# A change to a kernel

A Trainium2 kernel in raw Bass. Each change is traced through the code before it is run; then its result is given, and at the end why.

## The inputs

From the reference program:

~~~python
kernel_name = 'mk_conv_preact_d1_conv_nchw256_54c41c'
_drawn_inputs = setup_inputs
def setup_inputs(seed: int = 0):
    np.random.seed(seed)
    _w = jnp.asarray
    def _rec_inputs():
        import jax
        import jax.numpy as jnp
        _gk = jax.random.key(seed)
        x = -0.0003957 + 1 * jax.random.normal(jax.random.fold_in(_gk, 1), (64, 256, 28, 28), jnp.float32)
        return x
    x = _rec_inputs()
    def _L0_conv_setup():
        import jax, jax.numpy as jnp
        import numpy as np
        from jax import lax
        K = 8
        SCALE = 100.0
        @jax.custom_vjp
        def bin_w(x):
            return jnp.sign(x)
        def _bin_w_fwd(x):
            return (jnp.sign(x), None)
        def _bin_w_bwd(_, g):
            return (g,)
        bin_w.defvjp(_bin_w_fwd, _bin_w_bwd)
        @jax.custom_vjp
        def bin_a(x):
            return jnp.sign(x)
        def _bin_a_fwd(x):
            return (jnp.sign(x), x)
        def _bin_a_bwd(x, g):
            return (g * jnp.clip(2.0 - jnp.abs(2.0 * x), 0.0, None),)
        bin_a.defvjp(_bin_a_fwd, _bin_a_bwd)
        @jax.custom_vjp
        def sdp(m, z, rv):
            return (rv @ z)[0] + m
        def _sdp_fwd(m, z, rv):
            return ((rv @ z)[0] + m, rv)
        def _sdp_bwd(rv, g):
            grad_m = g
            grad_z = rv.T @ g[None, :] * np.sqrt(SCALE)
            return (grad_m, grad_z, jnp.zeros_like(rv))
        sdp.defvjp(_sdp_fwd, _sdp_bwd)
        def _forward(x, M, Z, alpha, rv):
            N = M.size
            m = M.reshape(N)
            z = Z.reshape(K, N)
            A = m * m + jnp.sum(z * z, axis=0) / SCALE
            inv = lax.rsqrt(A)
            m_used = m + lax.stop_gradient(m * inv - m)
            z_used = z + lax.stop_gradient(z * inv - z)
            w = sdp(m_used, z_used, rv)
            bw = bin_w(w).reshape(M.shape)
            ba = bin_a(x)
            out = lax.conv_general_dilated(ba, bw, window_strides=(1, 1), padding=((1, 1), (1, 1)), dimension_numbers=('NCHW', 'OIHW', 'NCHW'))
            return out * alpha
        key = jax.random.key(seed)
        k1, k2, k3, k4, k5 = jax.random.split(key, 5)
        x = jax.random.normal(k1, (64, 256, 28, 28), dtype=jnp.float32)
        M = jax.random.normal(k2, (256, 256, 3, 3), dtype=jnp.float32)
        Z = jax.random.normal(k3, (8, 256, 256, 3, 3), dtype=jnp.float32)
        alpha = jax.random.uniform(k4, (256, 1, 1), dtype=jnp.float32)
        rv = jax.random.normal(k5, (1, 8), dtype=jnp.float32) * np.float32(1.0 / np.sqrt(SCALE))
        return {'x': x, 'M': M, 'Z': Z, 'alpha': alpha, 'rv': rv}
    _L0_conv_all = _L0_conv_setup()
    _L0_conv_in = {k: v for k, v in _L0_conv_all.items() if k in ('M', 'Z', 'alpha', 'rv', )}
    del _L0_conv_all
    return {
        "x": x,
        "L0_conv_M": _L0_conv_in["M"],
        "L0_conv_Z": _L0_conv_in["Z"],
        "L0_conv_alpha": _L0_conv_in["alpha"],
        "L0_conv_rv": _L0_conv_in["rv"],
    }
def setup_inputs(seed=0):
    import zlib
    import numpy as np
    out = dict(_drawn_inputs(seed))
    spreads = {}
    factors = {}
    for name, (base, spread) in spreads.items():
        noise = np.random.default_rng([zlib.crc32(name.encode()), seed]).standard_normal(out[name].shape)
        drawn = base * np.exp(spread * noise) if base else spread * noise
        out[name] = jnp.asarray(drawn.astype(out[name].dtype))
    for name, factor in factors.items():
        out[name] = (out[name] * factor).astype(out[name].dtype)
    return out
~~~

## The kernel

This version passes the check below. Parts that the changes do not touch are left out, as marked.

~~~python
from contextlib import ExitStack
import concourse.bass as bass
from concourse import mybir
P = 128
ALU = mybir.AluOpType
ACT = mybir.ActivationFunctionType
BF16 = mybir.dt.bfloat16
F32 = mybir.dt.float32
F32R = mybir.dt.float32r
I32 = mybir.dt.int32
I16 = mybir.dt.int16
U16 = mybir.dt.uint16
# ... lines 13 to 17 left out
TRI = 3
BODY = 4
TOP_ROWS = 17
SPLIT = 14
# ... lines 22 to 31 stand in the diff
    HALVES = C // P
    assert H == W and HALVES == 2 and CO == C and CI == C and KH == 3 and KW == 3
# ... lines 34 to 41 left out
    TILES = TRI + 2
# ... lines 43 to 48 left out
    SLOTS = TRI * BODY
    SIGNS = (H + 2) * PITCH + 2
    TAPS = KH * KW
    CB = 32
    CW = CB * TAPS
    UNITS = HALVES * CI // CB
    LOADS = UNITS // 2
    PARTS = P // CB
    GROUP_UNITS = UNITS // HALVES
# ... lines 58 to 76 stand in the diff
    out_v = out.rearrange("n (h p) a b -> n p h (a b)", p=P)
    z_v = Z.rearrange("(q k) (h j o) i a b -> q h o k j (i a b)", k=KQ, j=KQ, o=QUAD)
    m_v = M.rearrange("o i a b -> o (i a b)")
    alpha_v = alpha.rearrange("(h p) a b -> h p (a b)", p=P)
    with ExitStack() as ctx:
        def sb(name, shape, dt):
            return ctx.enter_context(nc.sbuf_tensor(name, shape, dt))
        def psum(name, shape, dt):
            return ctx.enter_context(nc.psum_tensor(name, shape, dt))
        def sem(name):
            return ctx.enter_context(nc.semaphore(name))
        x_flat = sb("x_sb", [P, X_FLOATS], F32)
# ... lines 89 to 95 stand in the diff
        rv_sb = sb("rv_sb", [P, K], F32)
        alpha_sb = sb("alpha_sb", [P, HALVES], F32)
        ident = sb("ident", [P, 3, P], BF16)
        one = sb("one", [P, P], F32)
        hundredth = sb("hundredth", [P, QUAD], F32)
        select = sb("select", [P, KQ, QUAD], F32)
        mix = sb("mix", [P, K // KQ, QUAD], F32)
        unread = sb("unread", [P, 2, PIX], BF16)
        bn = sb("bn", [P, TRI, 4, 6], F32)
        chan = sb("chan", [P, BODY, BLOCK // 4, 4], F32)
        grp = sb("grp", [P, BODY + TRI, BLOCK // 4, 4], F32)
        by_value = sb("by_value", [P, 2, BLOCK], F32)
# ... lines 108 to 110 left out
        var = sb("var", [P, BODY, TRI, 2], F32)
        var_eps = sb("var_eps", [P, BODY, TRI, 2], F32)
        rstd = sb("rstd", [P, BODY, TRI, 2], F32)
        shift = sb("shift", [P, BODY, TRI, 2], F32)
# ... lines 115 to 122 stand in the diff
        w_sign = low_flat[:, 2 * QR * CW:2 * QR * CW + HALVES * PARTS * CW].bitcast(BF16).rearrange(
# ... lines 124 to 135 stand in the diff
        borders_zero = sem("borders_zero")
        mix_step = sem("mix_step")
        z_squares_done = sem("z_squares_done")
# ... lines 139 to 144 stand in the diff
        w_done = sem("w_done")
        w_sign_done = sem("w_sign_done")
        taps_done = sem("taps_done")
        act_wts_done = sem("act_wts_done")
        dve_wts_done = sem("dve_wts_done")
        act_sums_done = sem("act_sums_done")
        dve_sums_done = sem("dve_sums_done")
        bn_step = sem("bn_step")
        grp_step = sem("grp_step")
        grp_done = sem("grp_done")
        var_step = sem("var_step")
        var_done = sem("var_done")
        rstd_done = sem("rstd_done")
        shift_done = sem("shift_done")
        signs_done = sem("signs_done")
        first_done = sem("first_done")
        rest_done = sem("rest_done")
        part_done = sem("part_done")
        whole_done = sem("whole_done")
# ... lines 164 to 176 stand in the diff
        def bodies(eng, body):
            body(0, BODY, True, False)
# ... lines 179 to 189 left out
        END, ONE = BODY, BODY + 1
        FIRST = tuple(TILES + i for i in range(2 * TRI))
        LAST = tuple((END, b) for b in FIRST) + ((ONE, TILES), (ONE, TILES + 1))
        BEFORE = (TRIPLES - 1) * TRI * HALVES
        def first_tile(k):
            return 0 if isinstance(k, int) and k <= 0 else k * TILES + 1
        LAST_TILE = first_tile(TRIPLES - 1)
        def bank(b):
            return (b + 1) % TILES
# ... lines 199 to 215 left out
        block = ctx.enter_context(nc.Block())
        @block.sync
        def _(sp):
            def load_weights(c):
                b, h = divmod(c, HALVES)
# ... lines 221 to 234 stand in the diff
                sp.dma_start(x_sb[:, slot_of(t, j)], x_v[r * SLOTS + TRI * t + j]).then_inc(x_loaded[slot_of(t, j)], 16)
            def store(r, t, j):
                sp.wait_ge(out_done, (r * SLOTS + TRI * t + j + 1) * HALVES)
# ... lines 238 to 250 stand in the diff
                    store(r, t, 0)
                    store(r, t, 1)
                    if width(t + BODY, last) > 0:
                        load(r, t + BODY, 0, first)
# ... lines 255 to 262 left out
            for j in range(TRI):
                sp.wait_ge(out_done, BEFORE + (j + 1) * HALVES)
                store_rows(END, j, 0, H)
            sp.wait_ge(rows_done, HALVES)
            store_rows(ONE, 0, 0, H // 2)
            sp.wait_ge(out_done, N * HALVES)
            store_rows(ONE, 0, H // 2, H)
            for n in range(SLOTS):
# ... lines 271 to 318 stand in the diff
                for t in range(KW):
                    tap = ROW_ORDER[g] * KW + t
                    o = taps_ps[n][:, t * P:(t + 1) * P]
                    if h == 0:
                        pe.matmul(o, v[:, tap, :], ident[:, 0], start=t == 0, stop=False, skip_group_check=True)
                    else:
                        pe.matmul(o, v[:, tap, :], ident[:, 1], start=False, stop=False, skip_group_check=True)
                        mm = pe.matmul(o, v[:, tap, :], ident[:, 2], start=False, stop=True, skip_group_check=True)
                if h == 1:
                    mm.then_inc(taps_done, 1)
            def pack_early(n):
                pe.wait_ge(w_sign_done, GROUP_UNITS)
                if n == 1:
                    pe.wait_ge(dve_wts_done, 1)
# ... lines 333 to 336 left out
            def products(t, b, at, n0, n1):
                for n in range(n0, n1):
# ... lines 339 to 346 left out
                    mm = pe.matmul(sums_of_tile(b, at, skip, drop), wts[:, ch, kh * KW + kw], e, start=n == 0,
                                   stop=n == PRODUCTS - 1, skip_group_check=True)
                return mm
            def first_products(t, b, at, images, number, begun=0):
                need(pe, low_done, number - TILES + 1)
                if begun < TAPS:
                    pe.wait_ge(signs_done, images * HALVES - 1)
                    products(t, b, at, begun, TAPS)
                pe.wait_ge(signs_done, images * HALVES)
                products(t, b, at, TAPS, SPLIT).then_inc(first_done, 1)
            def rest_products(t, b, at, number):
                pe.wait_ge(part_done, number + 1)
# ... lines 359 to 387 stand in the diff
            for n in range(TAP_ROUNDS, HALVES * TAP_ROUNDS):
                pack(n, 1)
            products(0, FIRST[1], 1, 0, TAPS)
# ... lines 391 to 415 left out
            for i, (t, b) in enumerate(LAST):
                images = N if t == ONE else N - TRI + (b - TILES) // 2
                first_products(t, b, bank(i), images, LAST_TILE + i)
                t, b = LAST[i - 1] if i > 0 else (END - 1, TILES - 1)
                rest_products(t, b, bank(i - 1), LAST_TILE + i - 1)
            rest_products(ONE, TILES + 1, bank(len(LAST) - 1), LAST_TILE + len(LAST) - 1)
        @block.scalar
        def _(act):
# ... lines 424 to 444 stand in the diff
                ch, slot = divmod(b * 2 + c % 2, PARTS)
                nc.scalar.activation(w_sign[:, ch, h, slot * CW:(slot + 1) * CW], w[:, c % QR],
                                     ACT.Sign).then_inc(w_sign_done, 1)
            def copy_taps(n):
                ch, g = divmod(n, TAP_ROUNDS)
                act.wait_ge(taps_done, n + 1)
                nt = TAPS // TAP_ROUNDS
                g = ROW_ORDER[g]
                nc.scalar.activation(wts[:, ch, g * nt:(g + 1) * nt].rearrange("p t o -> p (t o)"),
# ... lines 454 to 460 stand in the diff
                nc.scalar.activation(unread[:, 1], x0, ACT.Square, scale=1.0 / W,
                                     accum_out=chan[:, t % BODY, j, 1:2]).then_inc(act_sums_done, 1)
            def deviation(g, t, j0, j1):
                act.wait_ge(var_done, g + 1)
                nc.scalar.activation(rstd[:, t % BODY, j0:j1], var_eps[:, t % BODY, j0:j1],
                                     ACT.Abs_reciprocal_sqrt).then_inc(rstd_done, 1)
            def half_signs(k, g, t, j, h):
                act.wait_ge(shift_done, g + 1)
                need(act, rest_done, first_tile(k - 1))
# ... lines 470 to 474 left out
            def image_signs(k, g, t, j):
                for h in range(HALVES):
                    half_signs(k, g, t, j, h)
            def fraction(b, at, number):
                act.wait_ge(first_done, number + 1)
# ... lines 480 to 548 stand in the diff
            bodies(act, body)
            for i, (t, b) in enumerate(LAST):
                fraction(b, bank(i), LAST_TILE + i)
# ... lines 552 to 556 left out
        def _(pool):
# ... lines 558 to 580 left out
            def variance(g, t, j0, j1, spot=None):
                pool.wait_ge(grp_done, g + 1)
                v = slice(j0, j1)
                spot = t % BODY if spot is None else spot
                mean = grp[:, spot, v, 0:4:2]
                nc.gpsimd.tensor_tensor(mean_sq[:, t % BODY, v], mean, mean, ALU.mult).then_inc(var_step, 1)
# ... lines 587 to 598 left out
        def _(dve):
            dve.wait_ge(consts_loaded, 16 * (1 + HALVES))
            dve.wait_ge(const_step, 1 + KQ)
            for kq in range(K // KQ):
                nc.vector.tensor_scalar(mix[:, kq], select[:, 0], rv_sb[:, kq * KQ:kq * KQ + 1], None,
                                        ALU.mult).then_inc(mix_step, 1)
            for k in range(1, KQ):
                for kq in range(K // KQ):
                    dve.wait_ge(mix_step, (k - 1) * (K // KQ) + kq + 1)
# ... lines 608 to 638 stand in the diff
                dve.wait_ge(taps_done, n + 1)
                nt = TAPS // TAP_ROUNDS
# ... lines 641 to 646 stand in the diff
                    h, a = divmod(q, 2)
                    nc.vector.bn_stats(bn[:, i % TRI, q],
                                       x_sb[:, i, h, a * HALF_PIX:(a + 1) * HALF_PIX]).then_inc(bn_step, 1)
# ... lines 650 to 684 stand in the diff
            def group_add(g, t):
                dve.wait_ge(grp_step, g * 3 + 1)
                nc.vector.reduce_sum(group_sum[:, t % 2], by_value[:, t % 2].rearrange("p (g c) -> p g c", c=CPG),
                                     axis=mybir.AxisListType.X).then_inc(grp_step, 1)
            def group_scale(g, t):
                dve.wait_ge(grp_step, g * 3 + 2)
                nc.vector.tensor_scalar(group_mean[:, t % 2], group_sum[:, t % 2], 1.0 / CPG, None,
                                        ALU.mult).then_inc(grp_step, 1)
            def group_back(g, t, spot=None):
                spot = t % BODY if spot is None else spot
                dve.wait_ge(grp_step, g * 3 + 3)
                nc.vector.transpose(grp[:, spot].rearrange("p (g c) k -> p g (c k)", c=CPG // 4),
                                    group_mean[:, t % 2].unsqueeze(2).to_broadcast([P, BLOCK // CPG, CPG])
                                    ).then_inc(grp_done, 1)
            def negative_mean(g, t, j0, j1, spot=None):
                spot = t % BODY if spot is None else spot
                dve.wait_ge(rstd_done, g + 1)
                nc.vector.scalar_tensor_tensor(out=shift[:, t % BODY, j0:j1], in0=grp[:, spot, j0:j1, 0:4:2],
                                               scalar=-1.0, in1=rstd[:, t % BODY, j0:j1], op0=ALU.mult,
                                               op1=ALU.mult).then_inc(shift_done, 1)
            def high(v):
                return v.bitcast(I16)[..., 1::2]
            def high_sum(k, t, b, at, number):
# ... lines 708 to 710 left out
                nc.vector.scalar_tensor_tensor(out=image_tile(whole[:, t % 2], b),
                                               in0=flat_tile(conv_ps[at][:, 0:columns(b)], b),
                                               scalar=FRACTION / PACK, in1=flat_tile(fractions, b), op0=ALU.mult,
                                               op1=ALU.add).then_inc(whole_done, 1)
            def low_sum(k, t, b, at, number):
                dve.wait_ge(whole_done, number + 1)
                nc.vector.scalar_tensor_tensor(out=image_tile(low[:, t % 2], b),
                                               in0=image_tile(high(whole[:, t % 2]), b), scalar=-float(PACK),
                                               in1=flat_tile(conv_ps[at][:, 0:columns(b)], b), op0=ALU.mult,
                                               op1=ALU.add).then_inc(low_done, 1)
            def tile_sums(k, t, b, at, number):
                high_sum(k, t, b, at, number)
                low_sum(k, t, b, at, number)
            def outputs(t, j, tiles, done, r0=0, r1=H):
                dve.wait_ge(low_done, tiles)
                for h, v in ((1, high(whole[:, t % 2, j])), (0, low[:, t % 2, j])):
                    v = v.rearrange("p (a b) -> p a b", b=PITCH)[:, r0:r1, 0:W]
                    o = x_sb[:, slot_of(t, j), h].rearrange("p (a b) -> p a b", b=W)[:, r0:r1]
                    ins = nc.vector.scalar_tensor_tensor(out=o, in0=v, scalar=alpha_sb[:, h:h + 1], in1=o, op0=ALU.mult,
                                                         op1=ALU.add)
                    if done is not None:
                        ins.then_inc(done, 1)
            def group_steps(g, t, images, spot):
                group_turn(g, t, images)
# ... lines 735 to 785 stand in the diff
                bounded(2, 0, 2, TRI)
                low_sum(0, 0, FIRST[0], 0, 0)
# ... lines 788 to 794 stand in the diff
                low_sum(0, 0, FIRST[3], 3, 3)
                negative_mean(TRI, 1, 0, TRI)
                for j in range(TRI):
                    sums(0, 2, j, lambda: None)
            def body(r, count, first, last):
                for t in range(count):
                    k = r * BODY + t
                    if first and t == 0:
                        first_triple()
# ... lines 804 to 810 stand in the diff
                        if b == turn + 1:
                            group_back(k + 3, t + 1)
                        if b >= 2 and b - 2 < later and b > 2:
                            sums(r, t + STAT_LEAD, b - 2, lambda: tile_sums(k, t, b - 2, bank(b - 2), start + b - 2))
# ... lines 815 to 823 left out
                        if b == turn:
                            group_add(k + 3, t + 1)
# ... lines 826 to 832 stand in the diff
            tile_sums(TRIPLES - 2, END - 1, TRI, bank(TRI), LAST_TILE - 2)
            group_add(TRIPLES + 2, ONE)
            group_scale(TRIPLES + 2, ONE)
            tile_sums(TRIPLES - 2, END - 1, TRI + 1, bank(TRI + 1), LAST_TILE - 1)
# ... lines 837 to 868 left out
~~~

## The check

Each version is built for the chip and then run in the instruction-level simulator with its race detector on. The run must end, and the outputs must be finite and agree with the reference within bounds. A version can fail by a data race, a semaphore race, a deadlock, NaN or inf, wrong values, a read of memory that it has not written, or a refusal by the build. The simulator fills memory that was never written with NaN and refuses most reads of bytes that still belong to an earlier tile.

## Change 1, to the kernel above

~~~diff
--- before.py
+++ after.py
@@ -22,10 +22,9 @@
 STAT_LEAD = 2
 OWN_SLOTS = 4
 ZR = 3
-SQ = 2
-MQ = 4
+MR = 2
 QR = 4
-ACT_DRAWS = 6
+ACT_DRAWS = 3
 def conv_preact(nc, x, M, Z, alpha, rv, out):
     N, C, H, W = x.shape
     K, CO, CI, KH, KW = Z.shape
@@ -58,19 +57,15 @@
     CPG = C // GROUPS
     BLOCK = 32
     assert BLOCK % CPG == 0 and TRI * 4 <= BLOCK
-    INV_LAG = 2
-    SIGN_LAG = 3
-    BUILD_AT = GROUP_UNITS + SIGN_LAG
+    BUILD_AT = GROUP_UNITS // 2
     TAP_ROUNDS = 3
     QUAD = 32
     ROW_ORDER = (1, 0, 2)
     KQ = P // QUAD
     assert K // KQ == 2 and TAPS == 9
     CONST_STEPS = 2 * 4 + 3 + 1 + 1 + KQ
-    TWIN = UNITS - 2
-    Z_DMAS = 16 * (K // KQ * KQ + 1)
+    DONE_EARLY = UNITS - 2
     PRODUCTS = HALVES * TAPS
-    EARLY = TRI
     Z_FLOATS = ZR * K * 2 * CW
     X_FLOATS = max(SLOTS * HALVES * PIX, OWN_SLOTS * HALVES * PIX + Z_FLOATS)
     x_v = x.rearrange("n (h p) a b -> n p h (a b)", p=P)
@@ -89,7 +84,7 @@
         signs = sb("signs", [P, 2 * TRI, HALVES, SIGNS], F32R)
         wts = sb("wts", [P, HALVES, TAPS, P], F32R)
         m_sb = sb("m_sb", [P, ZR, 2 * CW], F32)
-        m_sq = sb("m_sq", [P, MQ, CW], F32)
+        m_sq = sb("m_sq", [P, MR, 2 * CW], F32)
         part = sb("part", [P, TILES, 512], I32)
         whole = sb("whole", [P, 2, TRI, SPAN], I32)
         low = sb("low", [P, 2, TRI, SPAN], F32)
@@ -115,8 +110,8 @@
         x_sb = x_flat[:, 0:SLOTS * HALVES * PIX].rearrange("p (s h f) -> p s h f", h=HALVES, f=PIX)
         z_sb = x_flat[:, OWN_SLOTS * HALVES * PIX:OWN_SLOTS * HALVES * PIX + Z_FLOATS].rearrange(
             "p (r q j f) -> p r q j f", r=ZR, q=K // KQ, j=KQ)
-        z_sq = whole[:].bitcast(F32).rearrange("p r t f -> p (r t f)")[:, 0:SQ * K * CW].rearrange(
-            "p (r k f) -> p r k f", r=SQ, k=K)
+        z_sq = whole[:].bitcast(F32).rearrange("p r t f -> p (r t f)")[:, 0:2 * K * CW].rearrange(
+            "p (k f) -> p k f", k=K)
         low_flat = low[:].rearrange("p r t f -> p (r t f)")
         inv = low_flat[:, 0:QR * CW].rearrange("p (r f) -> p r f", r=QR)
         w = low_flat[:, QR * CW:2 * QR * CW].rearrange("p (r f) -> p r f", r=QR)
@@ -124,12 +119,11 @@
             "p (c h f) -> p c h f", c=HALVES, h=HALVES)
         conv_ps = [psum(f"conv_ps{i}", [P, 512], F32) for i in range(TILES)]
         wt_ps = [psum(f"wt_ps{i}", [P, 512], F32) for i in range(3)]
-        a_ps = conv_ps[3:5]
-        q_ps = [conv_ps[2], wt_ps[0], wt_ps[1]]
-        taps_ps = [wt_ps[2], wt_ps[2], wt_ps[2], wt_ps[2], wt_ps[0], a_ps[0]]
+        q_ps = [conv_ps[2], conv_ps[3], conv_ps[4], wt_ps[0]]
+        a_ps = wt_ps[1:3]
+        taps_ps = [conv_ps[1], conv_ps[1], conv_ps[1], conv_ps[2], conv_ps[3], wt_ps[1]]
         consts_loaded = sem("consts_loaded")
-        z_loaded = [sem(f"z_loaded{i}") for i in range(ZR)]
-        last_loaded = sem("last_loaded")
+        part_loaded = [[sem(f"part_loaded{p}_{i}") for i in range(ZR)] for p in range(K // KQ)]
         x_loaded = [sem(f"x_loaded{i}") for i in range(SLOTS)]
         stored = [sem(f"stored{i}") for i in range(SLOTS)]
         const_step = sem("const_step")
@@ -139,6 +133,7 @@
         dve_squares_done = sem("dve_squares_done")
         m_squares_done = sem("m_squares_done")
         q_done = sem("q_done")
+        a_first_done = sem("a_first_done")
         a_done = sem("a_done")
         a_full = sem("a_full")
         inv_done = sem("inv_done")
@@ -164,13 +159,13 @@
         low_done = sem("low_done")
         out_done = sem("out_done")
         rows_done = sem("rows_done")
-        def loaded_unit(c):
-            return z_loaded[c // 2 % ZR], Z_DMAS * (c // 2 // ZR + 1)
-        def loaded_part(p):
-            return (last_loaded, 16 * KQ) if p == 1 else (z_loaded[(LOADS - 1) % ZR],
-                                                          Z_DMAS * ((LOADS - 1) // ZR) + 16 * (KQ + 1))
-        def part_number(c, p):
-            return c + 2 * p + 1
+        def loaded(c, p):
+            return part_loaded[p][c % ZR], 16 * (KQ + 1 - p) * (c // ZR + 1)
+        def part_number(c, p, u=0):
+            return 2 * c + p + 1 + (u if c == LOADS - 1 and p == 1 else 0)
+        ALONE = (0, 1, 5)
+        def alone(n):
+            return len([i for i in ALONE if i < n]) if isinstance(n, int) else len(ALONE)
         def need(eng, s, value):
             if not (isinstance(value, int) and value <= 0):
                 eng.wait_ge(s, value)
@@ -221,14 +216,15 @@
                 need(sp, q_done, 2 * (c - ZR + 1))
                 need(sp, z_squares_done, 2 * (c - ZR + 1))
                 need(sp, dve_squares_done, 2 * (c - ZR + 1))
-                need(sp, m_squares_done, 2 * (c - ZR + 1))
+                need(sp, m_squares_done, c - ZR + 1)
                 cols = slice(b * 2 * CW, (b + 1) * 2 * CW)
                 for kq in range(K // KQ):
-                    loaded = last_loaded if c == LOADS - 1 and kq == 1 else z_loaded[c % ZR]
                     for j in range(KQ):
-                        sp.dma_start(z_sb[:, c % ZR, kq, j], z_v[kq, h, :, :, j, cols]).then_inc(loaded, 16)
+                        sp.dma_start(z_sb[:, c % ZR, kq, j], z_v[kq, h, :, :, j, cols]
+                                     ).then_inc(part_loaded[kq][c % ZR], 16)
                     if kq == 0:
-                        sp.dma_start(m_sb[:, c % ZR], m_v[h * P:(h + 1) * P, cols]).then_inc(loaded, 16)
+                        sp.dma_start(m_sb[:, c % ZR], m_v[h * P:(h + 1) * P, cols]
+                                     ).then_inc(part_loaded[kq][c % ZR], 16)
             def load(r, t, j, first):
                 if not (first and laps(t, j) == 0):
                     sp.wait_ge(stored[slot_of(t, j)], (r + laps(t, j)) * 16)
@@ -238,13 +234,13 @@
                 sp.dma_start(out_v[r * SLOTS + TRI * t + j], x_sb[:, slot_of(t, j)]).then_inc(stored[slot_of(t, j)], 16)
             for c in range(LOADS):
                 load_weights(c)
-                if c == LOADS - 6:
+                if c == 1:
                     load(0, 0, 0, True)
             for i in range(1, SLOTS):
                 if i == OWN_SLOTS:
                     sp.wait_ge(q_done, UNITS)
-                    sp.wait_ge(z_squares_done, part_number(UNITS - 1, 1))
-                    sp.wait_ge(dve_squares_done, part_number(UNITS - 1, 1))
+                    sp.wait_ge(z_squares_done, part_number(LOADS - 1, 1, 1))
+                    sp.wait_ge(dve_squares_done, part_number(LOADS - 1, 1, 1))
                 load(0, i // TRI, i % TRI, True)
             def body(r, count, first, last):
                 for t in range(count):
@@ -271,48 +267,37 @@
                 sp.wait_ge(stored[n], 16 * (len(range(n, N, SLOTS)) + (1 if n == slot_of(ONE, 0) else 0)))
         @block.tensor
         def _(pe):
-            def q_sums(c, kq):
-                cols = slice(c % 2 * CW, (c % 2 + 1) * CW)
-                for j in range(KQ):
-                    mm = pe.matmul(q_ps[c % 3][j * QUAD:(j + 1) * QUAD, 0:CW], mix[:, kq],
-                                   z_sb[:, c // 2 % ZR, kq, j, cols], start=kq == 0, stop=kq == K // KQ - 1)
-                if kq == 0:
+            def q_sums(c, p):
+                pe.wait_ge(*loaded(c, p))
+                for u in range(2):
+                    unit, cols = 2 * c + u, slice(u * CW, (u + 1) * CW)
+                    if p == 0:
+                        need(pe, w_done, unit - 3)
                     for j in range(KQ):
-                        pe.matmul(q_ps[c % 3][j * QUAD:(j + 1) * QUAD, 0:CW], one[:, j * QUAD:(j + 1) * QUAD],
-                                  m_sb[:, c // 2 % ZR, cols], start=False, stop=False)
-                return mm
-            def unit_q(c):
-                pe.wait_ge(*loaded_unit(c))
-                need(pe, w_done, c - 2)
-                q_sums(c, 0)
-                q_sums(c, 1).then_inc(q_done, 1)
-            def first_q(c):
-                pe.wait_ge(*loaded_part(0))
-                need(pe, w_done, c - 2)
-                q_sums(c, 0)
-            def second_q(c):
-                pe.wait_ge(*loaded_part(1))
-                q_sums(c, 1).then_inc(q_done, 1)
-            def a_sums(c, kq):
-                for j in range(KQ):
-                    mm = pe.matmul(a_ps[c % 2][j * QUAD:(j + 1) * QUAD, 0:CW], hundredth[:],
-                                   z_sq[:, c % SQ, kq * KQ + j], start=kq == 0, stop=kq == K // KQ - 1)
-                return mm
-            def unit_a(c):
-                pe.wait_ge(z_squares_done, c + 1)
-                pe.wait_ge(dve_squares_done, c + 1)
-                need(pe, a_full, c - 1)
-                a_sums(c, 0)
-                a_sums(c, 1).then_inc(a_done, 1)
-            def first_a(c):
-                pe.wait_ge(z_squares_done, part_number(c, 0))
-                pe.wait_ge(dve_squares_done, part_number(c, 0))
-                need(pe, a_full, c - 1)
-                a_sums(c, 0)
-            def second_a(c):
-                pe.wait_ge(z_squares_done, part_number(c, 1))
-                pe.wait_ge(dve_squares_done, part_number(c, 1))
-                a_sums(c, 1).then_inc(a_done, 1)
+                        mm = pe.matmul(q_ps[unit % 4][j * QUAD:(j + 1) * QUAD, 0:CW], mix[:, p],
+                                       z_sb[:, c % ZR, p, j, cols], start=p == 0, stop=p == 1)
+                    if p == 1:
+                        mm.then_inc(q_done, 1)
+                if p == 0:
+                    for u in range(2):
+                        for j in range(KQ):
+                            pe.matmul(q_ps[(2 * c + u) % 4][j * QUAD:(j + 1) * QUAD, 0:CW],
+                                      one[:, j * QUAD:(j + 1) * QUAD], m_sb[:, c % ZR, u * CW:(u + 1) * CW],
+                                      start=False, stop=False)
+            def a_sums(c, p):
+                for u in range(2):
+                    unit = 2 * c + u
+                    pe.wait_ge(z_squares_done, part_number(c, p, u))
+                    pe.wait_ge(dve_squares_done, part_number(c, p, u))
+                    if p == 0:
+                        need(pe, a_full, unit - 1)
+                    for j in range(KQ):
+                        mm = pe.matmul(a_ps[u][j * QUAD:(j + 1) * QUAD, 0:CW], hundredth[:],
+                                       z_sq[:, p * KQ + j, u * CW:(u + 1) * CW], start=p == 0, stop=p == 1)
+                    if p == 1:
+                        mm.then_inc(a_done, 1)
+                    elif u == 1:
+                        mm.then_inc(a_first_done, 1)
             def pack(n, h):
                 ch, g = divmod(n, TAP_ROUNDS)
                 v = w_sign[:, ch, h].rearrange("p (i t) -> p t i", t=TAPS)
@@ -359,29 +344,20 @@
                 products(t, b, at, SPLIT, PRODUCTS).then_inc(rest_done, 1)
             pe.wait_ge(const_step, CONST_STEPS)
             pe.wait_ge(mix_step, K)
-            for c in range(TWIN):
-                unit_q(c)
-                if c >= 1:
-                    unit_a(c - 1)
+            for c in range(LOADS):
+                for p in range(K // KQ):
+                    q_sums(c, p)
+                    a_sums(c, p)
                 if BUILD_AT <= c < BUILD_AT + TAP_ROUNDS:
                     pack_early(c - BUILD_AT)
-            first_q(TWIN)
-            unit_a(TWIN - 1)
-            first_q(TWIN + 1)
-            first_a(TWIN)
-            first_a(TWIN + 1)
-            second_q(TWIN)
-            second_q(TWIN + 1)
-            second_a(TWIN)
-            second_a(TWIN + 1)
-            pe.wait_ge(dve_wts_done, 2)
-            pe.wait_ge(w_sign_done, TWIN)
+            pe.wait_ge(w_done, DONE_EARLY)
+            pe.wait_ge(w_sign_done, DONE_EARLY)
             pack(TAP_ROUNDS, 0)
-            pe.wait_ge(w_done, TWIN)
             pack(TAP_ROUNDS + 1, 0)
-            pe.wait_ge(a_full, TWIN + 1)
+            pe.wait_ge(a_full, UNITS - 1)
             pack(TAP_ROUNDS + 2, 0)
             pe.wait_ge(act_wts_done, 1)
+            pe.wait_ge(dve_wts_done, 2)
             pe.wait_ge(signs_done, 1)
             products(0, FIRST[0], 0, 0, TAPS)
             pe.wait_ge(w_sign_done, UNITS)
@@ -424,21 +400,19 @@
             act.dma_start(rv_sb[:], rv.to_broadcast([P, K])).then_inc(consts_loaded, 16)
             for h in range(HALVES):
                 act.dma_start(alpha_sb[:, h:h + 1], alpha_v[h]).then_inc(consts_loaded, 16)
-            def squares(c, k0, k1):
-                z = z_sb[:, c // 2 % ZR].rearrange("p q j f -> p (q j) f")[:, k0:k1, c % 2 * CW:(c % 2 + 1) * CW]
-                nc.scalar.activation(z_sq[:, c % SQ, k0:k1], z, ACT.Square).then_inc(z_squares_done, 1)
-            def unit_squares(c):
-                act.wait_ge(*loaded_unit(c))
-                need(act, a_done, c - SQ + 1)
-                squares(c, 0, ACT_DRAWS)
-            def part_squares(c, p):
-                act.wait_ge(*loaded_part(p))
-                need(act, a_done, c - SQ + 1)
-                squares(c, p * KQ, (p + 1) * KQ - 1)
+            def part_squares(c, p, c0=0, c1=2 * CW):
+                act.wait_ge(*loaded(c, p))
+                if p == 0:
+                    need(act, a_first_done, c)
+                else:
+                    need(act, a_done, 2 * c)
+                nc.scalar.activation(z_sq[:, p * KQ:p * KQ + ACT_DRAWS, c0:c1], z_sb[:, c % ZR, p, 0:ACT_DRAWS, c0:c1],
+                                     ACT.Square).then_inc(z_squares_done, 1)
             def unit_inv(c):
                 act.wait_ge(a_full, c + 1)
                 need(act, w_done, c - QR + 1)
-                nc.scalar.activation(inv[:, c % QR], m_sq[:, c % MQ], ACT.Abs_reciprocal_sqrt).then_inc(inv_done, 1)
+                nc.scalar.activation(inv[:, c % QR], m_sq[:, c // 2 % MR, c % 2 * CW:(c % 2 + 1) * CW],
+                                     ACT.Abs_reciprocal_sqrt).then_inc(inv_done, 1)
             def unit_sign(c):
                 act.wait_ge(w_done, c + 1)
                 b, h = divmod(c // 2, HALVES)
@@ -454,7 +428,8 @@
                                      taps_ps[n][:, 0:nt * P], ACT.Copy).then_inc(act_wts_done, 1)
             def sums(r, t, j):
                 act.wait_ge(x_loaded[slot_of(t, j)], (r + laps(t, j) + 1) * 16)
-                need(act, act_sums_done, (r * SLOTS + TRI * t + j - EARLY) * 2)
+                n = r * SLOTS + TRI * t + j
+                need(act, act_sums_done, (n - alone(n)) * 2)
                 x0 = x_sb[:, slot_of(t, j), 0]
                 nc.scalar.activation(unread[:, 0], x0, ACT.Copy, scale=1.0 / PIX,
                                      accum_out=chan[:, t % BODY, j, 0:1]).then_inc(act_sums_done, 1)
@@ -480,69 +455,89 @@
                 need(act, whole_done, number - TILES + 1)
                 nc.scalar.activation(part[:, at, 0:columns(b)], conv_ps[at][:, 0:columns(b)], ACT.Copy,
                                      scale=-FRACTION / PACK, bias=FRACTION / 2).then_inc(part_done, 1)
-            for c in range(TWIN):
-                if c >= INV_LAG:
-                    unit_inv(c - INV_LAG)
-                if c >= SIGN_LAG:
-                    unit_sign(c - SIGN_LAG)
-                unit_squares(c)
-                if c == TWIN - 4:
+            for c in range(LOADS - 1):
+                part_squares(c, 0)
+                if c >= 1:
+                    unit_inv(2 * c - 2)
+                    unit_inv(2 * c - 1)
+                if c == BUILD_AT + 2:
+                    copy_taps(1)
+                part_squares(c, 1)
+                if c >= 1:
+                    unit_sign(2 * c - 2)
+                    unit_sign(2 * c - 1)
+                if c == LOADS - 4:
                     deviation(0, 0, 0, 1)
                     act.wait_ge(borders_zero, 1)
-                if c == TWIN - 3:
+                if c == LOADS - 3:
                     half_signs(0, 0, 0, 0, 0)
-                if c == TWIN - 2:
+                if c == LOADS - 2:
                     half_signs(0, 0, 0, 0, 1)
-                if c == BUILD_AT + 2:
-                    copy_taps(1)
-            unit_inv(TWIN - 2)
-            unit_sign(TWIN - 3)
-            part_squares(TWIN, 0)
-            unit_sign(TWIN - 2)
-            part_squares(TWIN + 1, 0)
-            unit_inv(TWIN - 1)
-            part_squares(TWIN, 1)
-            unit_sign(TWIN - 1)
-            part_squares(TWIN + 1, 1)
-            unit_inv(TWIN)
-            unit_inv(TWIN + 1)
-            unit_sign(TWIN)
-            unit_sign(TWIN + 1)
+            part_squares(LOADS - 1, 0)
+            unit_inv(UNITS - 4)
+            unit_inv(UNITS - 3)
+            part_squares(LOADS - 1, 1, 0, CW)
+            part_squares(LOADS - 1, 1, CW, 2 * CW)
+            unit_sign(UNITS - 4)
+            unit_inv(UNITS - 2)
+            unit_sign(UNITS - 3)
+            unit_inv(UNITS - 1)
+            unit_sign(UNITS - 2)
+            unit_sign(UNITS - 1)
             for n in range(TAP_ROUNDS, HALVES * TAP_ROUNDS):
                 copy_taps(n)
             def first_triple():
+                sums(0, 0, 2)
                 fraction(FIRST[0], 0, 0)
                 deviation(1, 0, 1, 2)
                 fraction(FIRST[1], 1, 1)
                 image_signs(0, 1, 0, 1)
-                sums(0, 1, 0)
-                fraction(FIRST[2], 2, 2)
                 deviation(2, 0, 2, TRI)
                 image_signs(0, 2, 0, 2)
+                fraction(FIRST[2], 2, 2)
+                sums(0, 1, 0)
+                fraction(FIRST[3], 3, 3)
                 sums(0, 1, 1)
-                fraction(FIRST[3], 3, 3)
-                sums(0, 1, 2)
                 fraction(FIRST[4], 4, 4)
                 deviation(TRI, 1, 0, TRI)
                 image_signs(1, TRI, 1, 0)
                 fraction(FIRST[5], 0, 5)
                 image_signs(1, TRI, 1, 1)
+                image_signs(1, TRI, 1, 2)
+            def second_triple():
+                fraction(0, bank(0), first_tile(1))
                 sums(0, 2, 0)
                 sums(0, 2, 1)
-                image_signs(1, TRI, 1, 2)
+                fraction(1, bank(1), first_tile(1) + 1)
                 sums(0, 2, 2)
+                fraction(2, bank(2), first_tile(1) + 2)
+                sums(0, 3, 0)
+                deviation(TRI + 1, 2, 0, TRI)
+                image_signs(2, TRI + 1, 2, 0)
+                fraction(3, bank(3), first_tile(1) + 3)
+                image_signs(2, TRI + 1, 2, 1)
+                fraction(4, bank(4), first_tile(1) + 4)
+                image_signs(2, TRI + 1, 2, 2)
+                sums(0, 3, 1)
+                sums(0, 3, 2)
             def body(r, count, first, last):
                 for t in range(count):
                     k = r * BODY + t
                     if first and t == 0:
                         first_triple()
                         continue
+                    if first and t == 1:
+                        second_triple()
+                        continue
                     later, then = width(t + STAT_LEAD, last), width(t + 1, last)
+                    late = first and t == 2
                     for b in range(TILES):
-                        if b < later:
+                        if b < later and not late:
                             sums(r, t + STAT_LEAD, b)
                         fraction(b, bank(b), first_tile(k) + b)
-                        if b == (2 if first and t == 1 else 1):
+                        if b < later and late:
+                            sums(r, t + STAT_LEAD, b)
+                        if b == (2 if late else 1):
                             deviation(k + 3, t + 1, 0, then)
                         if 2 <= b < 2 + then:
                             image_signs(k + 1, k + 3, t + 1, b - 2)
@@ -608,31 +603,29 @@
                     nc.vector.scalar_tensor_tensor(out=mix[:, kq], in0=select[:, k],
                                                    scalar=rv_sb[:, kq * KQ + k:kq * KQ + k + 1], in1=mix[:, kq],
                                                    op0=ALU.mult, op1=ALU.add).then_inc(mix_step, 1)
-            def squares(c, k0, k1):
-                z = z_sb[:, c // 2 % ZR].rearrange("p q j f -> p (q j) f")[:, k0:k1, c % 2 * CW:(c % 2 + 1) * CW]
-                nc.vector.tensor_tensor(z_sq[:, c % SQ, k0:k1], z, z, ALU.mult).then_inc(dve_squares_done, 1)
-            def unit_squares(c):
-                dve.wait_ge(*loaded_unit(c))
-                need(dve, a_done, c - SQ + 1)
-                squares(c, ACT_DRAWS, K)
-            def part_squares(c, p):
-                dve.wait_ge(*loaded_part(p))
-                need(dve, a_done, c - SQ + 1)
-                squares(c, (p + 1) * KQ - 1, (p + 1) * KQ)
-            def unit_m_squares(c):
-                need(dve, inv_done, c - MQ + 1)
-                m = m_sb[:, c // 2 % ZR, c % 2 * CW:(c % 2 + 1) * CW]
-                nc.vector.tensor_tensor(m_sq[:, c % MQ], m, m, ALU.mult).then_inc(m_squares_done, 1)
+            def part_squares(c, p, c0=0, c1=2 * CW):
+                dve.wait_ge(*loaded(c, p))
+                if p == 0:
+                    need(dve, a_first_done, c)
+                else:
+                    need(dve, a_done, 2 * c)
+                z = z_sb[:, c % ZR, p, ACT_DRAWS:KQ, c0:c1]
+                nc.vector.tensor_tensor(z_sq[:, p * KQ + ACT_DRAWS:(p + 1) * KQ, c0:c1], z, z,
+                                        ALU.mult).then_inc(dve_squares_done, 1)
+            def m_squares(c):
+                need(dve, inv_done, 2 * (c - MR + 1))
+                nc.vector.tensor_tensor(m_sq[:, c % MR], m_sb[:, c % ZR], m_sb[:, c % ZR],
+                                        ALU.mult).then_inc(m_squares_done, 1)
             def unit_a_sum(c):
                 dve.wait_ge(a_done, c + 1)
-                dve.wait_ge(m_squares_done, c + 1)
-                nc.vector.tensor_tensor(m_sq[:, c % MQ], a_ps[c % 2][:, 0:CW], m_sq[:, c % MQ],
-                                        ALU.add).then_inc(a_full, 1)
+                dve.wait_ge(m_squares_done, c // 2 + 1)
+                m = m_sq[:, c // 2 % MR, c % 2 * CW:(c % 2 + 1) * CW]
+                nc.vector.tensor_tensor(m, a_ps[c % 2][:, 0:CW], m, ALU.add).then_inc(a_full, 1)
             def unit_w(c):
                 dve.wait_ge(inv_done, c + 1)
                 dve.wait_ge(q_done, c + 1)
                 need(dve, w_sign_done, c - QR + 1)
-                nc.vector.tensor_tensor(w[:, c % QR], q_ps[c % 3][:, 0:CW], inv[:, c % QR],
+                nc.vector.tensor_tensor(w[:, c % QR], q_ps[c % 4][:, 0:CW], inv[:, c % QR],
                                         ALU.mult).then_inc(w_done, 1)
             def copy_taps(n):
                 ch, g = divmod(n, TAP_ROUNDS)
@@ -641,6 +634,8 @@
                 g = ROW_ORDER[g]
                 nc.vector.tensor_copy(wts[:, ch, g * nt:(g + 1) * nt].rearrange("p t o -> p (t o)"),
                                       taps_ps[n][:, 0:nt * P]).then_inc(dve_wts_done, 1)
+            def steps(n):
+                return alone(n) * 6 + (n - alone(n)) * 3
             def stats_of_both(i, q0, q1):
                 dve.wait_ge(x_loaded[i], 16)
                 for q in range(q0, q1):
@@ -650,35 +645,39 @@
             def sums_of_both(i):
                 t, j = divmod(i, TRI)
                 v, c = bn[:, j], chan[:, t, j]
-                dve.wait_ge(bn_step, i * 6 + 4)
+                dve.wait_ge(bn_step, steps(i) + 4)
                 for h in range(HALVES):
                     nc.vector.bn_aggr(c[:, 2 * h:2 * h + 2],
                                       v[:, 2 * h:2 * h + 2].rearrange("p c k -> p (c k)")).then_inc(bn_step, 1)
-                dve.wait_ge(bn_step, i * 6 + 6)
+                dve.wait_ge(bn_step, steps(i) + 6)
                 for h in range(HALVES):
                     ins = nc.vector.scalar_tensor_tensor(out=c[:, 2 * h + 1:2 * h + 2], in0=c[:, 2 * h:2 * h + 1],
                                                          scalar=c[:, 2 * h:2 * h + 1], in1=c[:, 2 * h + 1:2 * h + 2],
                                                          op0=ALU.mult, op1=ALU.add)
                 ins.then_inc(dve_sums_done, 1)
-            def sums(r, t, j, between):
+            def half_stats(r, t, j):
                 dve.wait_ge(x_loaded[slot_of(t, j)], (r + laps(t, j) + 1) * 16)
-                c = chan[:, t % BODY, j]
-                n = EARLY * 6 + (r * SLOTS + TRI * t + j - EARLY) * 3
                 for a in range(2):
                     nc.vector.bn_stats(bn[:, j, a], x_sb[:, slot_of(t, j), 1, a * HALF_PIX:(a + 1) * HALF_PIX]
                                        ).then_inc(bn_step, 1)
+            def half_sums(r, t, j):
+                c = chan[:, t % BODY, j]
+                n = steps(r * SLOTS + TRI * t + j)
                 dve.wait_ge(bn_step, n + 2)
-                between()
                 nc.vector.bn_aggr(c[:, 2:4], bn[:, j, 0:2].rearrange("p c k -> p (c k)")).then_inc(bn_step, 1)
                 dve.wait_ge(bn_step, n + 3)
                 nc.vector.scalar_tensor_tensor(out=c[:, 3:4], in0=c[:, 2:3], scalar=c[:, 2:3], in1=c[:, 3:4],
                                                op0=ALU.mult, op1=ALU.add).then_inc(dve_sums_done, 1)
+            def sums(r, t, j, between):
+                half_stats(r, t, j)
+                between()
+                half_sums(r, t, j)
             def bounded(g, t, j0, j1):
                 dve.wait_ge(var_step, (g + 1) * 2)
                 nc.vector.tensor_scalar(var_eps[:, t % BODY, j0:j1], var[:, t % BODY, j0:j1], 0.0, GN_EPS, ALU.max,
                                         ALU.add).then_inc(var_done, 1)
             def group_turn(g, t, images):
-                need(dve, act_sums_done, (images - EARLY) * 2)
+                need(dve, act_sums_done, (images - alone(images)) * 2)
                 dve.wait_ge(dve_sums_done, images)
                 nc.vector.transpose(by_value[:, t % 2], chan[:, t % BODY].rearrange("p j k -> p (j k)")
                                     ).then_inc(grp_step, 1)
@@ -735,51 +734,44 @@
                 group_add(g, t)
                 group_scale(g, t)
                 group_back(g, t, spot)
-            for c in range(TWIN):
-                if c >= INV_LAG:
-                    unit_w(c - INV_LAG)
-                unit_squares(c)
-                unit_m_squares(c)
+            for c in range(LOADS - 1):
+                part_squares(c, 0)
+                m_squares(c)
                 if c >= 1:
-                    unit_a_sum(c - 1)
-                if c == TWIN - 8:
-                    stats_of_both(0, 0, 2)
-                if c == TWIN - 7:
-                    stats_of_both(0, 2, 4)
-                    sums_of_both(0)
-                    group_turn(0, 0, 1)
-                if c == TWIN - 6:
-                    group_add(0, 0)
-                    group_scale(0, 0)
-                    group_back(0, 0, BODY)
-                if c == TWIN - 5:
-                    bounded(0, 0, 0, 1)
-                if c == TWIN - 4:
-                    negative_mean(0, 0, 0, 1, BODY)
+                    unit_w(2 * c - 2)
+                    unit_w(2 * c - 1)
                 if c == BUILD_AT + 1:
                     copy_taps(0)
-            unit_w(TWIN - 2)
-            part_squares(TWIN, 0)
-            unit_m_squares(TWIN)
-            unit_a_sum(TWIN - 1)
+                part_squares(c, 1)
+                if c == 2:
+                    stats_of_both(0, 0, 4)
+                if c == 3:
+                    sums_of_both(0)
+                    group_steps(0, 0, 1, BODY)
+                if c == LOADS - 4:
+                    bounded(0, 0, 0, 1)
+                unit_a_sum(2 * c)
+                unit_a_sum(2 * c + 1)
+                if c == LOADS - 4:
+                    negative_mean(0, 0, 0, 1, BODY)
+            part_squares(LOADS - 1, 0)
+            m_squares(LOADS - 1)
+            unit_w(UNITS - 4)
+            unit_w(UNITS - 3)
+            part_squares(LOADS - 1, 1, 0, CW)
+            part_squares(LOADS - 1, 1, CW, 2 * CW)
             copy_taps(2)
-            part_squares(TWIN + 1, 0)
-            unit_m_squares(TWIN + 1)
-            unit_w(TWIN - 1)
-            part_squares(TWIN, 1)
-            part_squares(TWIN + 1, 1)
-            unit_a_sum(TWIN)
-            unit_a_sum(TWIN + 1)
-            unit_w(TWIN)
-            unit_w(TWIN + 1)
+            unit_a_sum(UNITS - 2)
+            unit_a_sum(UNITS - 1)
+            unit_w(UNITS - 2)
+            unit_w(UNITS - 1)
             stats_of_both(1, 0, 4)
             sums_of_both(1)
             group_steps(1, 0, 2, BODY + 1)
-            stats_of_both(2, 0, 1)
+            half_stats(0, 0, 2)
             bounded(1, 0, 1, 2)
             negative_mean(1, 0, 1, 2, BODY + 1)
-            stats_of_both(2, 1, 4)
-            sums_of_both(2)
+            half_sums(0, 0, 2)
             group_steps(2, 0, TRI, BODY + 2)
             def first_triple():
                 high_sum(0, 0, FIRST[0], 0, 0)
@@ -788,7 +780,9 @@
                 negative_mean(2, 0, 2, TRI, BODY + 2)
                 sums(0, 1, 0, lambda: tile_sums(0, 0, FIRST[1], 1, 1))
                 sums(0, 1, 1, lambda: None)
-                sums(0, 1, 2, lambda: tile_sums(0, 0, FIRST[2], 2, 2))
+                stats_of_both(2 * TRI - 1, 0, 4)
+                sums_of_both(2 * TRI - 1)
+                tile_sums(0, 0, FIRST[2], 2, 2)
                 group_steps(TRI, 1, 2 * TRI, 1)
                 high_sum(0, 0, FIRST[3], 3, 3)
                 bounded(TRI, 1, 0, TRI)
@@ -804,7 +798,7 @@
                         continue
                     later, then = width(t + STAT_LEAD, last), width(t + 1, last)
                     start = first_tile(k)
-                    turn = 1 if first and t == 1 else 0
+                    turn = {1: 3, 2: 1}.get(t, 0) if first else 0
                     for b in range(TILES):
                         if b == turn:
                             group_turn(k + 3, t + 1, k * TRI + TRI + then)
@@ -826,7 +820,7 @@
                             group_scale(k + 3, t + 1)
                         if b == turn + 1:
                             bounded(k + 3, t + 1, 0, then)
-                        if b == turn + 2:
+                        if b == min(turn + 2, TILES - 1):
                             negative_mean(k + 3, t + 1, 0, then)
             bodies(dve, body)
             group_turn(TRIPLES + 2, ONE, N)
~~~

### Trace

Step 1. The hunks in diff order.
- Constants: `SQ`, `MQ` become `MR = 2`; `ACT_DRAWS` 3; `BUILD_AT = 4`; `EARLY` goes.
- `m_sq` [P,2,576] for [P,4,288]; `z_sq` becomes one [8,576] buffer.
- PSUM: `q_ps` = conv 2,3,4 and wt 0; `a_ps` = wt 1,2; `taps_ps` = conv 1,1,1,2,3 and wt 1.
- Semaphores: `part_loaded[p][i]` replaces `z_loaded`/`last_loaded`; `a_first_done` is new; `loaded` and `alone` are new, `part_number` is changed.
- SP: new increments, an m count per load, x image 0 after c == 1.
- PE: `q_sums`/`a_sums` per load and part; the tail waits move.
- ACT: squares per part; image 2 now gets `sums(0, 0, 2)`; new `second_triple`.
- DVE: squares per part, `steps`, `half_stats`/`half_sums`; images 0, 1, 5 whole on DVE; `turn` 3 and 1.

Step 2. Sizes and operands. UNITS = 16, LOADS = 8, CW = 288. `m_sq` holds 1152 floats as before and `z_sq` 4608 as before. The DVE squares slice `ACT_DRAWS:KQ` is [P,1,576] on both sides. SBUF does not grow; PSUM stays at eight tensors.

Step 3. Do the load counts agree? Part 0 receives four z copies and one m, 80 per use; part 1 receives 64. `16 * (KQ + 1 - p) * (c // ZR + 1)` gives 80 and 64, doubling at c = 3. Load c = 3 reuses slot 0 only after `q_done` 2, `z_squares_done` 2, `dve_squares_done` 2 and `m_squares_done` 1, so every reader of load 0 has passed its wait; two uses of one semaphore never mix. At the end, squares total 7*2 + 3 = 17 and `part_number(7, 1, 1)` = 17. This agrees before x slots 4 and up overwrite z.

Step 4. Is single-buffered `z_sq` safe? Part 0 of load c waits `a_first_done` >= c, raised once per load on the u = 1 matmul. Part 1 waits `a_done` >= 2c. The Trainium skill's TensorE page says matmuls complete in program order, so the last increment covers both units. For load 7, `a_sums(7,1)` waits 16 then 17, matching the two half writes. Ordered.

Step 5. PSUM reuse. Unit n writes `q_ps[n % 4]` after `w_done` >= n-3, so unit n-4 has been read. `a_ps[u]` waits `a_full` >= unit-1, so unit-2 has been read. Tap round 3 takes conv 2 (last q unit 12) and round 4 conv 3 (unit 13); `pe.wait_ge(w_done, DONE_EARLY)` with 14 covers both. Round 5 takes wt 1, last unit 14, covered by `a_full` 15. Rounds 0 to 2 share conv 1; round 1 waits `dve_wts_done` 1. Round 2's wait is in left-out lines 333 to 336. `products(0, FIRST[1], 1, ...)` follows `act_wts_done` 1 and `dve_wts_done` 2. Waits before conv 2 and 3 take tiles may stand in left-out lines 391 to 415.

Step 6. Which signs does round 3 read? `w_sign[:, 1, 0]` comes from units 8, 9, 12, 13, so `w_sign_done` 14 suffices. Early rounds read channel 0, units 0 to 7, and wait for 8.

Step 7. `m_sq` and `inv`. `m_squares(c)` waits `inv_done` 2(c-1), so load c-2 has been read. `unit_a_sum` waits `m_squares_done` c//2+1. `unit_inv` waits `a_full` c+1 and `w_done` c-3. These hold at c = 0, 7 and 15.

Step 8. Deadlock, iteration 4. DVE does squares(4,0), m, w 6 and 7; ACT's inv 6 and 7 need `a_full` 8, which DVE raised in iteration 3. ACT signs 6 and 7 follow, PE's `pack_early(0)` sees 8. DVE copies tap 0 in iteration 5, before squares(5,1); PE's round 1 comes after that part. ACT copies round 1 in iteration 6, before squares(6,1). `bounded` at c = 4 precedes ACT's `deviation(0,...)`, then `negative_mean(0)`. In the tail, inv 14 needs a_sum 14, which needs `copy_taps(2)`, whose taps were packed at the end of PE's iteration 6. No cycle among the printed lines.

Step 9. `bn_step` counts. steps(0) = 0, steps(1) = 6, steps(2) = 12, steps(3) = 15, steps(5) = 21, steps(6) = 27. Images 0, 1, 5 raise four plus two; the others two plus one. `half_stats(0,0,2)` and `half_sums` raise 14 then 15 and wait for 14 and 15. ACT sums: image 3 waits (3-2)*2 = 2, image 6 waits 6; ACT has done 2, 3, 4. `group_turn(2, 0, 3)` waits `act_sums_done` 2. The counts agree.

Step 10. Image 2's statistics have moved to another engine: who else touches `chan[:, 0]` then? ACT's `sums(0, 0, 2)` writes `chan[:, 0, 2, 0:1]` and `1:2`. DVE's group turn reads `chan[:, t % BODY].rearrange("p j k -> p (j k)")`, all 32 columns of the triple, j = 2 included, whichever images it is meant for. It runs three times for triple 0: `group_turn(0,0,1)`, `group_turn(1,0,2)`, `group_turn(2,0,3)`.

The first is closed: ACT's `half_signs(0, 0, 0, 0, 0)` waits `shift_done` 1, which lies behind that turn. The third is closed by `act_sums_done` 2.

For the second, DVE's order is w 15, `stats_of_both(1, 0, 4)`, `sums_of_both(1)`, `group_steps(1, 0, 2, BODY + 1)`. Its wait is (2 - alone(2))*2 = 0, dropped, plus `dve_sums_done` 2. ACT's order is sign 15, `copy_taps` 3, 4, 5, then `sums(0, 0, 2)` first in `first_triple`. That waits `x_loaded[2]` 16; the need value is (2-2)*2 = 0, dropped.

Could another wait put ACT behind the DVE turn? `copy_taps(5)` waits `taps_done` 6; PE's h = 1 packs wait `w_sign_done` 16, which reaches back to DVE's w 15, before the turn. SP loads slot 2 without any wait on group work. `deviation(1, ...)`, which does depend on the turn through `var_done`, comes after the sums in ACT's program. Nothing orders the ACT accumulator write against the DVE transpose read of the same bytes. In the version before, `stats_of_both(2, ...)` kept image 2 on DVE, so the statistics of images 0 to 2 in `chan[:, 0]` were all written by the reader's own engine.

The value read there is not used for image 1, so the output may well be right; the access is still an unordered read and write.

Step 11. Remaining places. Triple 1: ACT writes images 3 and 4 and DVE image 5, and the single turn waits 6 images. In `second_triple`, ACT's `deviation(TRI + 1, ...)` stands before `fraction(3)`, and DVE's turn at b = 3 needs only image sums 6 to 8, already queued. `bounded` and `negative_mean` both fall at b = 4, in that order. Nothing more is found.

Step 12. The weight pipeline closes throughout. The only fault found is step 10: ACT's write of `chan[:, 0, 2, 0:2]` against DVE's `group_turn(1, 0, 2)`, unordered on every schedule. The race detector is expected to report it; a deadlock or wrong values look much less likely. The forecast is a data race.

Verdict before the run: it fails with a data race (chance of passing: 9 in 100).

### Result

The version failed with a data race.

~~~text
RaceCondition: Single-core race (core 0)
READ(chan) without proper synchronization with prior op WRITE(chan) which is Activation instruction #60, but this READ is only synchronized with Activation instructions through #54.
Prior Instruction I-2810 : ACT Activation wait:S[x_loaded2]>=16 out=[dt.bfloat16@unread_set:[[1568, 128], [1, 784]], dt.float32@chan_set+8:[[128, 128], [1, 1]]] in=[dt.float32@x_sb_set+3136:[[20096, 128], [1, 784]], 0, 0.0012755102040816326, 0] func=ActivationFunctionType.Copy  update:S[act_sums_done]++1
Current Instruction I-3953 : DVE StreamTranspose wait:S[dve_sums_done]>=2 out=[dt.float32@by_value_set:[[64, 128], [1, 32]]] in=[dt.float32@chan_set:[[128, 128], [1, 32]]]  update:S[grp_step]++1
~~~

## Trying a fix

Step 10 found this: I-2810 is ACT's `sums(0, 0, 2)`, writing `chan+8`; I-3953 is the transpose of `group_turn(1, 0, 2)`, waiting `dve_sums_done` 2. ACT must write after that read: behind `deviation(1, 0, 1, 2)`, whose `var_done` 2 follows it, without tying image 1 to image 2.

~~~diff
--- before.py
+++ after.py
@@ -488,7 +488,7 @@
                 copy_taps(n)
             def first_triple():
-                sums(0, 0, 2)
                 fraction(FIRST[0], 0, 0)
                 deviation(1, 0, 1, 2)
+                sums(0, 0, 2)
                 fraction(FIRST[1], 1, 1)
                 image_signs(0, 1, 0, 1)
~~~

`var_done` 2 comes from `bounded(1, 0, 1, 2)`, behind the transpose through `group_back` and Pool, so the write follows the read. `group_turn(2, 0, TRI)` still waits `act_sums_done` 2, and no count changes. The new risk is a cycle: ACT now needs `bounded(1, ...)` first, but DVE issues that before needing image 2's sums, and `fraction(FIRST[0], 0, 0)` needs only image 0. A fault hidden in the later triples remains possible, though a pass is likelier. Chance of passing: 83 in 100.

The patched version passed the check.

The pass confirms that the move orders write behind read; part of the link through Pool is left out, though DVE's `group_add(1, 0)`, which waits for the transpose's `grp_step` and stands before `bounded(1, 0, 1, 2)`, already gives the order. That `fraction(FIRST[0], 0, 0)` needs only image 0 rests on left-out lines 391 to 415. The patched version was not run on a chip. It cures the fault but gives up overlapping image 2's ACT sums with image 1's group work. "ACT must write after that read" is too strong: with `sums(0, 0, 2)` left first, waiting `act_sums_done` 2 before the second turn orders them too, though it ties image 1's turn to image 2's sums. "without tying image 1 to image 2" overlooks `half_stats(0, 0, 2)` before `bounded(1, 0, 1, 2)`.

## Why change 1 failed

The message reports a read that is not synchronized with an earlier write to its bytes. A read and a write of the same bytes on two engines need an order, in either direction, whether or not the value is used. Before the change, DVE wrote image 2's statistics behind the second turn, and `group_add(1, 0)`, which waits for the transpose's `grp_step`, stood between.

On a chip the damage is likely nil (not run): the transposes and the group sum keep each column apart, and the printed consumers take image 1 alone; Pool's call of `variance` is left out.

The trace in hindsight. The forecast was right, and step 10 decided it: it names the write, the whole-block read, the threshold that comes to 0 and the `deviation(1, ...)` that stands too late. Steps 3 and 9 hold on a recount: 80 and 64 per load, 17 squares, `steps` 12, 15, 21 and 27.

Step 5 rested on left-out lines for round 2 and for the tiles in conv 2 and 3, and step 11 on a DVE loop body that is partly left out. The failure settles none of these; the patched version's pass leaves them without a report in the simulator. Step 10's remark that the stale value goes unused remains likely, not run.

To carry over. When a change moves one image's statistics to another engine, check every whole-block read of that buffer, including reads made for other images, for an order against the new writer; a count that excludes the image can drop to 0.
